# A change to a kernel

A Trainium2 kernel in raw Bass. Each change is traced through the code before it is run; then its result is given, and at the end why.

## The inputs

From the reference program:

~~~python
kernel_name = 'mk_prb_d2_jaxref_r8_6015a4'
~~~

The reference program's inputs, by name, type and shape:

~~~text
L0_attn_x: float32 [1, 2048, 128]
L0_attn_W: float32 [128]
L0_attn_U: float32 [128]
L0_attn_time_mix_k: float32 [1, 1, 128]
L0_attn_time_mix_v: float32 [1, 1, 128]
L0_attn_time_mix_r: float32 [1, 1, 128]
L0_attn_Wk: float32 [128, 128]
L0_attn_Wv: float32 [128, 128]
L0_attn_Wr: float32 [128, 128]
L0_attn_Wo: float32 [128, 128]
L0_ffn_wr: float32 [128, 8]
L0_ffn_br: float32 [8]
L0_ffn_w1: float32 [8, 128, 512]
L0_ffn_b1: float32 [8, 512]
L0_ffn_w2: float32 [8, 512, 128]
L0_ffn_b2: float32 [8, 128]
L1_attn_w_qkv: float32 [128, 384]
L1_attn_w_out: float32 [128, 128]
L1_ffn_W_r: float32 [128, 128]
L1_ffn_W_k: float32 [128, 128]
L1_ffn_W_v: float32 [128, 128]
L1_ffn_mu_r: float32 [128]
L1_ffn_mu_k: float32 [128]
~~~

## The kernel

This version passes the check below. Parts that the changes do not touch are left out, as marked.

~~~python
import concourse.bass as bass
from concourse import mybir
from contextlib import ExitStack
import math
def two_layer_kernel(nc: bass.Bass, x, vecs, w_t, router_w, router_b, expert_w1, expert_w2, expert_b1, expert_b2, w_qkv, w_out, out):
    fp32, bf16, fp16 = mybir.dt.float32, mybir.dt.bfloat16, mybir.dt.float16
    i32, u32 = mybir.dt.int32, mybir.dt.uint32
    ALU, ACT, AX = mybir.AluOpType, mybir.ActivationFunctionType, mybir.AxisListType
    P = 128
    T, C = x.shape[1], x.shape[2]
    NT = T // P
    CH = 512
    NC = T // CH
    TPC = CH // P
    E = router_w.shape[1]
    F = expert_w1.shape[2]
    NF = F // P
    RING = 3
# ... lines 19 to 21 left out
    XW = C + 4
    H, HD = 16, 8
    G, HG = 4, 4
# ... lines 25 to 27 left out
    SCALE = float(HD) ** -0.5
    UNIT = 2.0 ** 23
    SPLIT = (2.0 ** 12 * SCALE / math.log(2.0), 2.0 ** 11)
    NEG = -1e38
    KV, KM = NKT - 1, NKT - 2
# ... lines 33 to 42 left out
    EPS = 1e-5
    SAFE = 226.0
    x_t = x.rearrange("a (n p) c -> p (a n) c", p=P)
# ... lines 46 to 52 stand in the diff
    SHIFT = -0.5 * SCALE * UNIT / math.log(2.0) / (HD * KONE)
    wide_qk = nc.dram_tensor("wide_qk", (2, C, T), fp32, kind="Internal").ap()
    wide_y = nc.dram_tensor("wide_y", (C, T), fp32, kind="Internal").ap()
    ctx = ExitStack()
    with ctx:
        def sb(name, shape, dt=fp32):
            return ctx.enter_context(nc.sbuf_tensor(name, shape, dt))
        def sem(name):
            return ctx.enter_context(nc.semaphore(name))
        psum = ctx.enter_context(nc.psum_tensor("psum", [P, 8, CH], fp32))
        bank = [psum[:, i, :] for i in range(8)]
        xs = sb("xs", [P, NT, C])
        xn = sb("xn", [P, NT, XW])
        xnT = sb("xnT", [P, T + 1])
        buf_a = sb("buf_a", [P, T])
        buf_b = sb("buf_b", [P, T])
        ident = sb("ident", [P, P])
        ones = sb("ones", [P, P])
        before = sb("before", [P, P])
        vec = sb("vec", [P, 7])
        wts = sb("wts", [P, 7, C])
        mix = sb("mix", [P, 5, 2, C])
        wqkv = sb("wqkv", [P, 3 * C])
# ... lines 76 to 110 left out
        w2 = region_q[:, 0:E * F]
        w1 = region_q[:, E * F:E * F + RING * F].rearrange("p (s n) -> p s n", s=RING)
        dd = region_q[:, E * F + RING * F:E * F + RING * F + T]
        xr = buf_b[:, 0:RING * C].rearrange("p (s n) -> p s n", s=RING)
        ye = buf_b[:, RING * C:2 * RING * C].rearrange("p (s n) -> p s n", s=RING)
        row_id = buf_b[:, 2 * RING * C:2 * RING * C + MT].bitcast(u32)
        va32 = v_aug[:, :, :, :].rearrange("p n h d -> p (n h d)")
        hT = va32[:, 0:RING * F].rearrange("p (s n) -> p s n", s=RING)
# ... lines 119 to 125 stand in the diff
        best = sb("best", [P, NT])
        rev = sb("rev", [P, E])
        hot = sb("hot", [P, NT, E])
# ... lines 129 to 141 left out
        te = sb("te", [1, MT], i32)
        probe = sb("probe", [P, 1])
        decay = sb("decay", [P, 1])
        piece = wkv_in[:, 0:2 * T].bitcast(fp16).rearrange("p (s k t) -> p s k t", s=2, k=2)
        sq = wkv_in[:, 2 * T:2 * T + 2 * CH].bitcast(bf16).rearrange("p (r s t) -> p r s t", r=2, s=2)
# ... lines 147 to 152 left out
        headsel = sb("headsel", [P, 32], bf16)
        nmax = sb("nmax", [64, NC])
        nbest = sb("nbest", [64, 1])
        pairsum = sb("pairsum", [64, H])
        third = sb("third", [1, P])
        flagf = sb("flagf", [1, 1])
# ... lines 159 to 173 stand in the diff
        moe_out = [sem(f"moe_out{s}") for s in range(RING)]
        k_first_in = [sem(f"k_first_in{j}") for j in range(NC)]
        q_first_in, q_rest_in = sem("q_first_in"), sem("q_rest_in")
        k_in = [sem(f"k_in{g}") for g in range(G)]
        q_in = [sem(f"q_in{g}") for g in range(G)]
        wide_stored, wide_in, wide_shift_in, wide_packed = sem("wide_stored"), sem("wide_in"), sem("wide_shift_in"), sem("wide_packed")
        wide_y_in = sem("wide_y_in")
        y_packed = [sem(f"y_packed{i}") for i in range(2)]
        done_out = sem("done_out")
        def pairs_before(k):
            return 0 if k == 0 else 2 * NKT + (k - 1) * PAIRS
# ... lines 185 to 196 left out
        def _(sp):
            for j in range(NC):
                sp.dma_start(xs[:, TPC * j:TPC * (j + 1), :], x_t[:, TPC * j:TPC * (j + 1), :]).then_inc(x_in[j], 16)
# ... lines 200 to 202 left out
            sp.dma_start(wts[:, :, :], w_t.rearrange("p (m n) -> p m n", m=7)).then_inc(S["wts_in"], 16)
            sp.wait_ge(S["pad_ready"], 1)
            rt = routed.rearrange("(m p) c -> p m c", p=P)
# ... lines 206 to 212 stand in the diff
                sp.dma_start(wo_last[32 * h:32 * h + HD, :], w_out[C - HG * HD + HD * h:C - HG * HD + HD * (h + 1), :]).then_inc(S["wo_last_in"], 16)
            def load_w1(i, s):
                e = sp.value_load(te[0:1, bass.ds(i, 1)], min_val=0, max_val=E - 1)
                sp.dma_start(w1[:, s, :], expert_w1[bass.ds(e, 1), :, :].rearrange("a p n -> p (a n)")).then_inc(w1_in[s], 16)
            sp.wait_ge(S["slots_ready"], 1)
            for s in range(RING):
                load_w1(s, s)
            def load_rows(i, s):
                sp.dma_start(xr[:, s, :], routed[bass.ds(i * P, P), 0:C]).then_inc(rows_in[s], 16)
# ... lines 222 to 224 left out
            with nc.allow_non_contiguous_dma(reason="one word of each row"):
                sp.dma_start(row_id, rt[:, :, C].bitcast(u32)).then_inc(S["ids_in"], 16)
# ... lines 227 to 231 left out
                for s in range(RING):
                    reload(r * RING + s, s)
            for i in range(MT // RING * RING, MT):
# ... lines 235 to 241 stand in the diff
            for j in range(NC):
                sp.wait_ge(S["piece_ready"], 2 * j + 1)
                stack(1, 0, slice(CH * j, CH * (j + 1)), k_first_in[j])
                if j == 0:
                    sp.wait_ge(S["piece_ready"], 2)
                    stack(0, 0, slice(0, CH), q_first_in)
            sp.wait_ge(S["piece_ready"], 2 * NC)
            def pack(r, g):
                sp.wait_ge(S["y_ready"], r * G + g + 2)
                for h in range(HG):
                    sp.dma_start(yT[32 * g + HD * h:32 * g + HD * (h + 1), bass.ds(r * CH, CH)],
                                 y_g[32 * h:32 * h + HD, g % 2, :]).then_inc(y_packed[g % 2], 16)
            def store(j):
                sp.wait_ge(S["x1_ready"], NC + j + 1)
                sp.dma_start(out_t[:, TPC * j:TPC * (j + 1), :], xs[:, TPC * j:TPC * (j + 1), :]).then_inc(done_out, 16)
            def wide_attention():
                sp.wait_ge(S["wo_last_in"], 16 * HG)
                for i in range(2):
                    sp.wait_ge(y_packed[i], 16 * HG * 2 * (NQ - 1) + 16)
                sp.sem_inc(S["wide_clear"], 1)
# ... lines 262 to 266 left out
                sp.sem_inc(wide_packed, 16 * HG)
# ... lines 268 to 284 left out
            def last_block():
# ... lines 286 to 291 left out
                for half in range(2):
                    n = TPC * (NC - 1) + half * TPC // 2
                    sp.wait_ge(S["x1_ready"], 2 * NC + half)
                    sp.dma_start(out_t[:, n:n + TPC // 2, :], xs[:, n:n + TPC // 2, :]).then_inc(done_out, 16)
                sp.wait_ge(done_out, 16 * (NC + 1))
            for g in range(1, G):
                stack(1, g, slice(0, T), k_in[g])
                stack(0, g, slice(0, T), q_in[g])
                if g == 1:
                    stack(0, 0, slice(CH, T), q_rest_in)
            for s in range(2):
                sp.sem_inc(y_packed[s], 16)
            sp.wait_ge(S["flag_ready"], 1)
            wide = sp.value_load(flag[0:1, 0:1], min_val=0, max_val=1)
# ... lines 306 to 308 left out
            with sp.If(wide):
# ... lines 310 to 313 left out
        def _(pool):
            n = [0]
            def step(ins):
                n[0] += 1
                ins.then_inc(S["pool_step"], 1)
            def settle():
                pool.wait_ge(S["pool_step"], n[0])
# ... lines 321 to 333 stand in the diff
            step(pool.memset(xn[:, :, C + 1:XW], 0.0))
            settle()
            step(pool.affine_select(out=ident[:, :], in_=ones[:, :], compare_op=ALU.is_equal, fill=0.0,
                                    base=0, pattern=[[-1, P]], channel_multiplier=1))
            step(pool.affine_select(out=before[:, :], in_=ones[:, :], compare_op=ALU.is_gt, fill=0.0,
                                    base=0, pattern=[[1, P]], channel_multiplier=-1))
            settle()
            pool.sem_inc(S["ident_ready"], 1)
            def rsqrt(j):
                pool.wait_ge(S["ln_var"], j + 1)
                g = slice(TPC * (j % NC), TPC * (j % NC) + TPC)
# ... lines 345 to 347 left out
            step(pool.affine_select(out=headsel[:, :], in_=ones[:, 0:32], compare_op=ALU.is_ge, fill=0.0,
                                    base=0, pattern=[[-HD, 32]], channel_multiplier=1))
            step(pool.memset(third[:, :], 0.0))
            rsqrt(1)
            settle()
            step(pool.affine_select(out=headsel[:, :], in_=headsel[:, :], compare_op=ALU.is_ge, fill=0.0,
                                    base=HD - 1, pattern=[[HD, 32]], channel_multiplier=-1))
            step(pool.memset(third[0:1, 3::NB], SHIFT))
            rsqrt(2)
            step(pool.affine_select(out=pairsum[:, :], in_=ones[0:64, 0:H], compare_op=ALU.is_equal, fill=0.0,
                                    base=0, pattern=[[-1, H]], channel_multiplier=1))
            settle()
            step(pool.affine_select(out=pairsum[:, :], in_=pairsum[:, :], compare_op=ALU.not_equal, fill=1.0,
                                    base=-32, pattern=[[-1, H]], channel_multiplier=1))
# ... lines 362 to 382 left out
            for i in range(MT):
                pool.wait_ge(S["moe_y_ready"], i + 1)
                pool.indirect_dma_start(moe, bass.IndirectOffsetOnAxis(ap=row_id[:, i:i + 1], axis=0),
                                        ye[:, i % RING, :], None, bounds_check=T - 1, oob_is_err=False).then_inc(moe_out[i % RING], 16)
            pool.wait_ge(S["moe_y_mm"], MT)
            step(pool.memset(v_aug[:, :, :, HD:HD + 1], 1.0))
            settle()
            pool.sem_inc(S["v_ones"], 1)
            for j in range(NC, 2 * NC):
                rsqrt(j)
            def square(j):
                pool.wait_ge(S["relu_ready"], j + 1)
                c = slice(CH * j, CH * (j + 1))
                pool.tensor_tensor(buf_a[:, c], buf_a[:, c], buf_a[:, c], ALU.mult).then_inc(S["kact_ready"], 1)
# ... lines 397 to 399 left out
        def _(act):
            act.wait_ge(S["vec_in"], 16)
            act.activation(decay[:, :], vec[:, 0:1], ACT.Exp).then_inc(S["decay_exp"], 1)
            for j in range(NC):
                act.wait_ge(S["xT_mm"], j + 1)
                act.activation(xnT[:, 1 + CH * j:1 + CH * (j + 1)], bank[j % 2], ACT.Copy).then_inc(S["xT_ready"], 1)
            for j in range(NC):
                c = slice(CH * j, CH * (j + 1))
                act.wait_ge(S["k_mm"], j + 1)
                act.activation(kf[:, c], bank[2], ACT.Copy).then_inc(S["k_ready"], 1)
                act.wait_ge(S["v_mm"], j + 1)
# ... lines 411 to 416 stand in the diff
            act.wait_ge(S["wkv_args"], NC)
            act.activation(arg[:, NC - 1, :, :], arg[:, NC - 1, :, :], ACT.Exp).then_inc(S["wkv_exps"], 1)
            def copy_xT(i, s):
                act.wait_ge(S["moe_xT_mm"], i + 1)
                act.activation(xrT[:, s, :], bank[0][:, 0:P], ACT.Copy).then_inc(S["moe_xT_ready"], 1)
            def gelu(i, s):
                e = act.value_load(te[0:1, bass.ds(i, 1)], min_val=0, max_val=E - 1)
                act.wait_ge(S["moe_h_mm"], i + 1)
                for f in range(NF):
                    g = act.activation(hT[:, s, f * P:(f + 1) * P], bank[5 + s][:, f * P:(f + 1) * P], ACT.Gelu,
                                       bias=b1[:, bass.ds(e * NF + f, 1)])
                g.then_inc(S["moe_h_ready"], 1)
            def copy_y(i, s, before):
                act.wait_ge(S["moe_y_mm"], i + 1)
                if before is not None:
# ... lines 432 to 438 stand in the diff
            gelu(0, 0)
            for i in range(RING):
                copy_xT(i + 2, (i + 2) % RING)
# ... lines 442 to 455 left out
            def copy_turned(j):
                act.wait_ge(S["xT_mm"], NC + j + 1)
                act.activation(xnT[:, 1 + CH * j:1 + CH * (j + 1)], bank[j % 2], ACT.Copy).then_inc(S["xT_ready"], 1)
            def copy_v(j):
                act.wait_ge(S["v2_mm"], j + 1)
# ... lines 461 to 467 stand in the diff
                if 0 < j < NC - 1:
                    copy_turned(j + 1)
                c = slice(CH * j, CH * (j + 1))
                if j >= 2:
                    act.wait_ge(S["norm_mm"], 2 * (j - 1))
                for s, done in ((1, "k2_mm"), (0, "q_mm")):
                    act.wait_ge(S[done], j + 1)
                    act.activation(piece[:, s, 0, c], bank[2 + s], ACT.Copy, scale=SPLIT[s]).then_inc(S["high_ready"], 1)
                    act.activation(sq[:, j % 2, s, :], bank[2 + s], ACT.Square).then_inc(S["sq_ready"], 1)
# ... lines 477 to 485 stand in the diff
            def wide_attention():
                with act.Fori(0, G) as g:
                    with act.Fori(0, NQ) as r:
# ... lines 489 to 492 left out
            def exps(n):
                act.wait_ge(S["scores_mm"], n + 1)
                if n >= 8:
                    act.wait_ge(S["pv_mm"], products_at(n - 8) + 1)
# ... lines 497 to 504 stand in the diff
            with act.If(wide):
                wide_attention()
            with act.Else():
                for n in range(pairs_before((NQ - 1) * G), pairs_before(GROUPS)):
                    exps(n)
        @block.vector
        def _(dve):
            n = [0]
            def step(ins):
                n[0] += 1
                ins.then_inc(S["dve_step"], 1)
            def settle():
                dve.wait_ge(S["dve_step"], n[0])
            def tile_stats(j):
                for t in range(TPC * j, TPC * j + TPC):
                    step(dve.bn_stats(stats[:, t, :], xs[:, t, :]))
                settle()
                for t in range(TPC * j, TPC * j + TPC):
# ... lines 523 to 525 left out
                dve.tensor_scalar(veps[:, g], mv[:, g, 1], EPS, None, ALU.add).then_inc(S["ln_var"], 1)
# ... lines 527 to 593 left out
            dve.tensor_copy(slot[:, :], slotf[:, :]).then_inc(S["slots_ready"], 1)
# ... lines 595 to 607 left out
            for j in range(NC):
                c, prev = slice(CH * j, CH * (j + 1)), slice(CH * j + 1, CH * (j + 1) + 1)
                dve.wait_ge(S["wkv_exps"], j + 1)
                dve.wait_ge(S["v_ready"], j + 1)
                settle()
                step(dve.tensor_tensor(tmp, arg[:, j, 1, :], vf[:, c], ALU.mult))
                step(dve.tensor_tensor_scan(b_run[:, prev], arg[:, j, 0, :], arg[:, j, 1, :], b_run[:, CH * j:CH * j + 1], ALU.mult, ALU.add))
                settle()
                step(dve.tensor_tensor_scan(a_run[:, prev], arg[:, j, 0, :], tmp, a_run[:, CH * j:CH * j + 1], ALU.mult, ALU.add))
                settle()
                step(dve.tensor_tensor(tmp2, arg[:, j, 2, :], a_run[:, c], ALU.mult))
                step(dve.tensor_tensor(arg[:, j, 0, :], arg[:, j, 2, :], b_run[:, c], ALU.mult))
                step(dve.tensor_tensor(arg[:, j, 1, :], arg[:, j, 3, :], vf[:, c], ALU.mult))
                dve.wait_ge(S["e_ready"], j + 1)
                settle()
                step(dve.tensor_tensor(arg[:, j, 0, :], arg[:, j, 0, :], arg[:, j, 3, :], ALU.add))
                settle()
                step(dve.scalar_tensor_tensor(arg[:, j, 0, :], ef[:, c], 1.0, arg[:, j, 0, :], ALU.add, ALU.mult))
                step(dve.tensor_tensor(tmp2, tmp2, arg[:, j, 1, :], ALU.add))
# ... lines 627 to 629 left out
                dve.tensor_tensor(buf_a[:, c], tmp2, arg[:, j, 0, :], ALU.mult).then_inc(S["rwkv_ready"], 1)
            dve.wait_ge(S["rwkv_ready"], NC)
            step(dve.memset(k_stack[:, :, :], KONE))
            step(dve.memset(q_stack[:, :, :], 0.0))
# ... lines 634 to 643 stand in the diff
                dve.sem_inc(S["x1_ready"], 1)
                tile_stats(j)
                if j:
                    normalise(j - 1, 1)
# ... lines 648 to 677 stand in the diff
                for s in range(2):
                    dve.wait_ge(S["wide_mm"], s + 1)
                    dve.tensor_copy(region_q[:, s * T:(s + 1) * T], four).then_inc(S["wide_copied"], 1)
                dve.memset(k_aug[0:HD + 1, :, :], 1.0).then_inc(S["wide_ones"], 1)
                dve.sem_inc(S["wide_top"], 1)
                dve.sem_inc(S["wide_div"], 3)
                dve.sem_inc(S["wide_y"], 1)
                with dve.Fori(0, G) as g:
                    dve.wait_ge(S["wide_y"], g * NQ + 1)
                    dve.tensor_copy(wide_v, v_aug[:, :, bass.ds(g * HG, HG), :]).then_inc(S["wide_vs"], 1)
                    for t in range(NT):
                        for h in range(HG):
                            dve.wait_ge(S["wide_top_mm"], g * (NT * HG) + (t * HG + h + 1))
                            dve.tensor_reduce(top[:, t, h:h + 1], psum[:, 0:NC, :], AX.XY, ALU.max).then_inc(S["wide_top"], 1)
                    dve.wait_ge(S["wide_turn"], g + 1)
                    dve.tensor_scalar(wide_shift, psum[0:HG, NC:2 * NC, :].rearrange("h b t -> h (b t)"), -1.0, None, ALU.mult).then_inc(S["wide_shifts"], 1)
                    with dve.Fori(0, NQ) as r:
# ... lines 695 to 700 left out
                        dve.sem_inc(S["shuffle_turn"], 1)
# ... lines 702 to 709 left out
            def relu(j):
                dve.wait_ge(S["fk_mm"], j + 1)
                dve.tensor_scalar(buf_a[:, CH * j:CH * (j + 1)], bank[7 - j % 2], 0.0, None, ALU.max).then_inc(S["relu_ready"], 1)
# ... lines 713 to 718 left out
            def mixing_v(j):
                c = slice(CH * j, CH * (j + 1))
                dve.wait_ge(S["fkv_mm"], j + 1)
                settle()
                dve.tensor_tensor(buf_b[:, c], buf_b[:, c], bank[7 - j % 2], ALU.mult).then_inc(S["z_ready"], 1)
            def divide(r, g):
                n = r * G + g
                dve.wait_ge(S["pv_mm"], NKT * (n + 1))
                dve.wait_ge(S["div_step"], 2 * n + 1)
                dve.transpose(y_t, bank[6 + g % 2]).then_inc(S["acc_free"], 1)
                dve.wait_ge(S["acc_free"], n + 3)
                dve.reciprocal(y_den[:, :], y_t3[:, :, HD]).then_inc(S["div_step"], 1)
                dve.wait_ge(S["div_step"], 2 * n + 2)
                dve.wait_ge(S["y_ready"], n + 1)
                dve.tensor_tensor(y_z3[:, :, 0:HD], y_t3[:, :, 0:HD], y_den[:, :].unsqueeze(2).to_broadcast([P, CH // 32, HD]),
                                  ALU.mult).then_inc(S["div_step"], 1)
                dve.wait_ge(S["div_step"], 2 * n + 3)
                dve.wait_ge(y_packed[g % 2], r * (16 * HG * 2) + 16 * HG * (g // 2) + 16)
                dve.transpose(y_g[:, g % 2, :], y_z).then_inc(S["y_ready"], 1)
            def finish(j):
                xj = xs[:, TPC * j:TPC * (j + 1), :].rearrange("p n c -> p (n c)")
                dve.wait_ge(S["proj_mm"], j + 1)
                dve.tensor_tensor(xj, xj, bank[7 - j % 2], ALU.add).then_inc(S["x1_ready"], 1)
            dve.sem_inc(S["acc_free"], 2)
            dve.sem_inc(S["div_step"], 1)
            dve.sem_inc(S["y_ready"], 1)
            def copy_v(j):
                dve.wait_ge(S["v2_mm"], j + 1)
                dve.tensor_copy(v_aug[:, TPC * j:TPC * (j + 1), :, 0:HD],
                                bank[7].rearrange("p (t h d) -> p t h d", t=TPC, h=H)).then_inc(S["v_aug_ready"], 1)
            def v_read(k, t):
                c = t // 3
# ... lines 751 to 753 left out
                dve.tensor_scalar(v_bits[c][:, CH * (t % 3):CH * (t % 3 + 1)], bank[6 + k % 2], EXP_BIAS, 0.0,
                                  ALU.add, ALU.max).then_inc(S["v_read"], 1)
            def v_split(k, c):
                dve.wait_ge(S["v_read"], NV * (k - 1) + 3 * (c + 1))
                dve.wait_ge(S["v_done"], 2 * (k - 1) + c)
                step(dve.tensor_scalar(v_mant.bitcast(i32), v_bits[c], 0x7fffff, 0x3f800000, ALU.bitwise_and, ALU.bitwise_or))
                settle()
                step(dve.tensor_scalar(v_bits[c], v_bits[c], 0x7f800000, None, ALU.bitwise_and))
            def v_term(i):
                settle()
                step(dve.scalar_tensor_tensor(v_sum, v_sum if i else v_mant, EXP_POLY[i], v_mant, ALU.add, ALU.mult))
            def v_scale(k, c):
# ... lines 766 to 768 left out
                dve.scalar_tensor_tensor(v_exp[k % 2][c], v_sum, EXP_POLY[3], v_bits[c].bitcast(fp32), ALU.add, ALU.mult).then_inc(S["v_done"], 1)
# ... lines 770 to 827 left out
            wide = dve.value_load(flag[0:1, 0:1], min_val=0, max_val=1)
# ... lines 829 to 832 left out
            def last_block():
# ... lines 834 to 841 left out
                for half in range(2):
# ... lines 843 to 848 left out
                    dve.tensor_tensor(y_z3[:, blocks, 0:HD], y_t3[:, blocks, 0:HD], y_den[:, blocks].unsqueeze(2).to_broadcast([P, CH // 64, HD]),
                                      ALU.mult).then_inc(S["tail_step"], 1)
                    dve.wait_ge(S["tail_step"], k + 3)
                    dve.transpose(y_g[:, 1, c], y_z[:, c]).then_inc(S["tail_step"], 1)
                for half in range(2):
                    n = TPC * (NC - 1) + half * TPC // 2
                    dve.wait_ge(S["proj_mm"], NC + half)
                    dve.tensor_tensor(xs[:, n:n + TPC // 2, :], xs[:, n:n + TPC // 2, :],
                                      psum[:, half * TPC // 2:(half + 1) * TPC // 2, 0:C], ALU.add).then_inc(S["x1_ready"], 1)
            with dve.If(wide):
# ... lines 859 to 862 left out
        def _(pe):
            pe.wait_ge(S["ident_ready"], 1)
            def transposes(j, turn):
                pe.wait_ge(S["xn_ready"], turn * NC + j + 1)
                if j >= 2:
                    pe.wait_ge(S["xT_ready"], turn * NC + j - 1)
                for t in range(TPC):
                    mm = pe.transpose(bank[j % 2][:, P * t:P * (t + 1)], xn[:, TPC * j + t, 0:C], ident[:, :])
                mm.then_inc(S["xT_mm"], 1)
            def router(j):
                pe.wait_ge(S["xT_ready"], j + 1)
# ... lines 874 to 882 stand in the diff
            for j in range(NC):
                if j + 1 < NC:
                    transposes(j + 1, 0)
                if j < 2:
                    fill(3)
# ... lines 888 to 890 left out
                mm = router(j)
            mm.then_inc(S["router_mm"], 1)
            def mixed(b, w, j, done, freed):
                if j:
                    pe.wait_ge(freed, j)
                pe.matmul(bank[b], mix[:, w, 0, :], xnT[:, 1 + CH * j:1 + CH * (j + 1)], start=True, stop=False)
                pe.matmul(bank[b], mix[:, w, 1, :], xnT[:, CH * j:CH * (j + 1)], start=False, stop=True).then_inc(done, 1)
            pe.wait_ge(S["mix_ready"], 3)
            for j in range(NC):
                mixed(2, 0, j, S["k_mm"], S["k_ready"])
                if j == 0:
                    pe.wait_ge(S["hot_ready"], 1)
# ... lines 903 to 910 stand in the diff
                    pe.wait_ge(S["moe_xT_ready"], i)
                pe.transpose(bank[0][:, 0:P], xr[:, s, :], ident[:, :]).then_inc(S["moe_xT_mm"], 1)
            def up(i, s, fills):
                pe.wait_ge(w1_in[s], 16 * fills)
                pe.wait_ge(S["moe_xT_ready"], i + 1)
                for f in range(NF):
                    mm = pe.matmul(bank[5 + s][:, P * f:P * (f + 1)], w1[:, s, P * f:P * (f + 1)], xrT[:, s, :], start=True, stop=True)
                mm.then_inc(S["moe_h_mm"], 1)
            def down(i, s, free=True):
                e = pe.value_load(te[0:1, bass.ds(i, 1)], min_val=0, max_val=E - 1)
                if free:
# ... lines 922 to 931 stand in the diff
            turn_x(1, 1, 1)
            up(0, 0, 1)
            for i in range(RING):
# ... lines 935 to 943 left out
            for i in range(RING * RUN, MT):
                if i + 2 < MT:
                    turn_x(i + 2, (i + 2) % RING, (i + 2) // RING + 1)
                if i + 1 < MT:
# ... lines 948 to 974 stand in the diff
            transposes(0, 1)
            for j in range(NC):
                if 0 < j < NC - 1:
                    transposes(j + 1, 1)
                pe.wait_ge(S["xT_ready"], NC + j + 1)
                c = slice(1 + CH * j, 1 + CH * (j + 1))
# ... lines 981 to 986 stand in the diff
                if j == 0:
                    transposes(1, 1)
# ... lines 989 to 1000 stand in the diff
                for s in range(2):
                    if s:
                        pe.wait_ge(S["wide_copied"], s)
                    for j in range(NC):
                        mm = pe.matmul(bank[j], wqkv[:, s * C:(s + 1) * C], xnT[:, 1 + CH * j:1 + CH * (j + 1)], start=True, stop=True)
                    mm.then_inc(S["wide_mm"], 1)
                pe.wait_ge(S["wide_copied"], 2)
                pe.sem_inc(S["wide_pv"], 1)
                pe.sem_inc(S["wide_exp"], 1)
                with pe.Fori(0, G) as g:
                    pe.wait_ge(wide_in, g * 32 + 32)
                    pe.wait_ge(S["wide_y"], g * NQ + 1)
                    for t in range(NT):
                        for h in range(HG):
                            pe.wait_ge(S["wide_top"], g * (NT * HG) + (t * HG + h + 1))
                            pe.sem_inc(S["wide_pe"], 1)
                            for b in range(NC):
                                mm = pe.matmul(bank[b], q_aug[0:HD, h, t * P:(t + 1) * P], k_aug[0:HD, h, CH * b:CH * (b + 1)], start=True, stop=True)
                            mm.then_inc(S["wide_top_mm"], 1)
                    pe.wait_ge(S["wide_top"], g * (NT * HG) + (NT * HG + 1))
                    for t in range(NT):
                        mm = pe.transpose(bank[NC + t // TPC][0:HG, P * (t % TPC):P * (t % TPC + 1)], top[:, t, :], ident[:, :])
                    mm.then_inc(S["wide_turn"], 1)
# ... lines 1024 to 1026 left out
                    pe.sem_inc(S["wide_pe"], 1)
                    with pe.Fori(0, NQ) as r:
                        for kt in range(NKT):
                            n = g * (NQ * NKT) + r * NKT + kt
                            pe.wait_ge(S["wide_exp"], n + 1)
                            pe.sem_inc(S["wide_pe"], 1)
                            for h in range(HG):
                                mm = pe.matmul(bank[h], k_aug[0:HD + 1, h, P * kt:P * (kt + 1)], q_aug[0:HD + 1, h, bass.ds(r * CH, CH)], start=True, stop=True)
                            mm.then_inc(S["wide_scores"], 1)
# ... lines 1036 to 1038 left out
                            for h in range(HG):
                                mm = pe.matmul(bank[6][32 * h:32 * h + HD + 1, :], wide_v[:, kt, h, :], wide_probs[:, h, :],
                                               start=(kt == 0), stop=(kt == NKT - 1))
                            mm.then_inc(S["wide_pv"], 1)
                pe.wait_ge(wide_y_in, 16)
                for j in range(NC):
# ... lines 1045 to 1050 stand in the diff
                    if r == 0:
                        pe.wait_ge(S["relu_ready"], g + 1)
                    if r == 1:
# ... lines 1054 to 1056 left out
                    if r == 3:
                        pe.wait_ge(S["x1_ready"], NC + g + 1)
# ... lines 1059 to 1061 left out
            def attend(k, kt):
                n = pairs_before(k) + 2 * kt
                if k == 0 and kt == 0:
                    pe.wait_ge(S["v_aug_ready"], 2)
                if k == 0 and kt == 2 * TPC:
                    pe.wait_ge(S["v_aug_ready"], 3)
                if k == 0 and kt == 3 * TPC:
                    pe.wait_ge(S["v_aug_ready"], 4)
# ... lines 1070 to 1072 left out
                for h in range(HG):
                    mm = value(k, kt, h, pair_probs[:, (2 * n + h) % 16, :])
                mm.then_inc(S["pv_mm"], 1)
            def attend_v(k):
                pe.wait_ge(S["v_done"], 2 * k)
                for t in range(HG):
                    kt, h = VTILES[t]
                    mm = value(k, kt, h, v_exp[k % 2][t // 3][:, CH * (t % 3):CH * (t % 3 + 1)])
                mm.then_inc(S["pv_mm"], 1)
            def attend_mixed(k):
# ... lines 1083 to 1087 left out
                for h in range(2, HG):
                    mm = value(k, KM, h, pair_probs[:, (2 * n + h - 2) % 16, :])
# ... lines 1090 to 1109 left out
            def scores(n):
# ... lines 1111 to 1119 left out
                for h in range(2 * half, 2 * half + 2):
                    mm = score(k, kt, h, 2 * (n % 3) + h % 2)
                mm.then_inc(S["scores_mm"], 1)
            def project_tile(b, j, t):
                k = TPC * j + t
                pe.matmul(bank[b][:, P * t:P * (t + 1)], yT[:, P * k:P * (k + 1)], wo1[:, :], start=True, stop=False)
                mm = pe.matmul(bank[b][:, P * t:P * (t + 1)], buf_b[:, P * k:P * (k + 1)], ident[:, :], start=False, stop=True)
                if t == TPC - 1:
                    mm.then_inc(S["proj_mm"], 1)
# ... lines 1129 to 1131 left out
            def mix_half(b, w, j, half, done):
                if half == 0:
                    pe.matmul(bank[b], mix[:, w, 0, :], xnT[:, 1 + CH * j:1 + CH * (j + 1)], start=True, stop=False)
                else:
                    pe.matmul(bank[b], mix[:, w, 1, :], xnT[:, CH * j:CH * (j + 1)], start=False, stop=True).then_inc(done, 1)
            def channel_mix(k, i):
# ... lines 1138 to 1145 left out
                if r == 2 and i == 0:
                    pe.wait_ge(S["kact_ready"], g + 1)
                    pe.matmul(bank[b], wts[:, 6, :], buf_a[:, CH * g:CH * (g + 1)], start=True, stop=True).then_inc(S["fkv_mm"], 1)
# ... lines 1149 to 1151 left out
                            pe.wait_ge(y_packed[s], 16 * HG * 2 * (g + 1) + 16)
                    for t in ((0,), (1, 2), (3,))[i]:
                        project_tile(b, g, t)
# ... lines 1155 to 1161 stand in the diff
                v_units = V_UNITS if k else V_FIRST
                if k + 1 < GROUPS:
                    if u in v_units:
# ... lines 1165 to 1170 left out
            def group(k):
                units = NKT - 2 if k else NKT
                for kt in range(units):
                    for n in range(pairs_before(k) + 2 * kt + 2, pairs_before(k) + 2 * kt + 4):
                        if n < pairs_before(GROUPS):
# ... lines 1176 to 1178 left out
                if k:
                    if k + 1 < GROUPS:
                        scores(pairs_before(k + 1) + 1)
                    attend_mixed(k)
            def last_block():
# ... lines 1184 to 1187 left out
                pe.wait_ge(S["exps_done"], pairs_before(GROUPS))
# ... lines 1189 to 1194 left out
                for half in range(2):
                    pe.wait_ge(S["tail_step"], 4 * half + 4)
                    for t in range(half * TPC // 2, (half + 1) * TPC // 2):
                        mm = pe.matmul(bank[t][:, 0:C], y_g[:, 1, P * t:P * (t + 1)], wo_last[:, :], start=False, stop=True)
# ... lines 1199 to 1202 left out
            wide = pe.value_load(flag[0:1, 0:1], min_val=0, max_val=1)
# ... lines 1204 to 1210 left out
def kernel(**inputs):
# ... lines 1212 to 1221 left out
    w1, b1, w2 = a["L0_ffn_w1"], a["L0_ffn_b1"], a["L0_ffn_w2"]
# ... lines 1223 to 1238 left out
~~~

## The check

Each version is built for the chip and then run in the instruction-level simulator with its race detector on. The run must end, and the outputs must be finite and agree with the reference within bounds. A version can fail by a data race, a semaphore race, a deadlock, NaN or inf, wrong values, a read of memory that it has not written, or a refusal by the build. The simulator fills memory that was never written with NaN and refuses most reads of bytes that still belong to an earlier tile. The race detector takes semaphore waits and drains, with what follows from them, as order. Queue order serves between TensorE's matmuls and transposes, except in the row-tile case below; on another engine it does not order a compute instruction's write after an earlier compute instruction's read, whatever the distance. It also counts as data races, when nothing orders them, two engines on one PSUM bank and 32-partition quadrant, reads included; two matmuls from different row tiles of one tiling mode into one bank and quadrant; and two Pool instructions in which different Q7 cores both read or both write the same 16 partitions, the cores being counted from each operand's start partition. A wait on an engine's compute instruction covers its earlier compute instructions. Most reads of SBUF or PSUM bytes last written under another tensor's name are refused, padding included.

## Change 1, to the kernel above

~~~diff
--- before.py
+++ after.py
@@ -46,7 +46,7 @@
     out_t = out.rearrange("a (n p) c -> p (a n) c", p=P)
     routed = nc.dram_tensor("routed", (ROWS, XW), fp32, kind="Internal").ap()
     moe = nc.dram_tensor("moe", (T, C), fp32, kind="Internal").ap()
-    moe_t = moe.rearrange("(n p) c -> p n c", p=P)
+    moe_t = moe.rearrange("(p n) c -> p n c", n=NT)
     NB = 4
     HR = NB * HD
     KONE = 2.0 ** 15
@@ -119,7 +119,8 @@
         xrT = va32[:, RING * F:RING * (F + P)].rearrange("p (s n) -> p s n", s=RING)
         b1 = sb("b1", [P, E * NF])
         spare = sb("spare", [P, E * C])
-        b2 = spare[0:1, :]
+        b2 = spare[0:TPC * E, 0:TPC * C]
+        hotT = spare[0:TPC * E, TPC * C:TPC * C + NC * P]
         rb = sb("rb", [P, E])
         rw = sb("rw", [P, E])
         score = sb("score", [P, NT, E])
@@ -159,15 +160,16 @@
         flag = sb("flag", [1, 1], i32)
         shift = sb("shift", [P, 1])
         names = """vec_in wts_in wq_in const_in routed_padded pool_step dve_step ident_ready decay_exp mix_ready ln_var ln_rstd xn_ready
-            xT_mm xT_ready router_mm hot_ready prefix_mm slots_ready k_mm v_mm r_mm k_ready v_ready e_ready
+            xT_mm xT_ready router_mm hot_ready prefix_mm hot_mm hot_turned bias_in slots_ready k_mm v_mm r_mm k_ready v_ready e_ready
             wkv_args wkv_exps rwkv_ready scattered scatter_near moe_xT_mm moe_xT_ready moe_h_mm moe_h_ready
-            moe_y_mm moe_y_ready shuffle_turn moe_in experts_in wo_last_in probed pad_ready v_ones ids_in attn_mm x1_ready
-            q_mm k2_mm v2_mm high_ready piece_ready sq_ready norm_mm norms_read flag_mm flag_ready shift_mm shifted v_aug_ready
+            moe_y_mm moe_y_ready shuffle_turn experts_in wo_last_in probed pad_ready v_ones ids_in attn_mm x1_ready
+            q_mm k2_mm v2_mm high_ready piece_ready sq_ready norm_mm norms_read flag_mm bound_ready flag_ready shift_mm shifted v_aug_ready
             norms_set fk_mm fr_mm fkv_mm relu_ready kact_ready fe_ready z_ready
             wide_clear wide_mm wide_copied wide_ones wide_vs wide_pe wide_top_mm wide_top wide_turn wide_shifts
             wide_scores wide_exp wide_pv wide_div wide_y wide_done
             v_scores v_read v_done scores_mm exps_done pv_mm acc_free tail_step div_step y_ready proj_mm""".split()
         S = {n: sem(n) for n in names}
+        moe_in = [sem(f"moe_in{j}") for j in range(NC)]
         x_in = [sem(f"x_in{j}") for j in range(NC)]
         w1_in = [sem(f"w1_in{s}") for s in range(RING)]
         rows_in = [sem(f"rows_in{s}") for s in range(RING)]
@@ -206,7 +208,8 @@
             sp.dma_start(rt, pad[:, :].unsqueeze(1).to_broadcast([P, MT, XW])).then_inc(S["routed_padded"], 16)
             sp.dma_start(w2.rearrange("p (e n) -> p e n", e=E), expert_w2.rearrange("e p n -> p e n")).then_inc(S["experts_in"], 16)
             sp.dma_start(b1[:, :], expert_b1).then_inc(S["experts_in"], 16)
-            sp.dma_start(b2, expert_b2).then_inc(S["experts_in"], 16)
+            for t in range(TPC):
+                sp.dma_start(b2[E * t:E * (t + 1), C * t:C * (t + 1)], expert_b2.rearrange("a (e c) -> (a e) c", e=E)).then_inc(S["bias_in"], 16)
             sp.dma_start(wqkv[:, :], w_qkv).then_inc(S["wq_in"], 16)
             sp.dma_start(wo1[:, :], w_out).then_inc(S["wq_in"], 16)
             for h in range(HG):
@@ -235,7 +238,9 @@
                 reload(i, i % RING)
             for s in range(RING):
                 sp.wait_ge(moe_out[s], 16 * len(range(s, MT, RING)))
-            sp.dma_start(buf_b.rearrange("p (n c) -> p n c", n=NT), moe_t).then_inc(S["moe_in"], 16)
+            for j in range(NC):
+                sp.dma_start(buf_b[:, CH * j:CH * (j + 1)].rearrange("p (n c) -> p n c", n=TPC),
+                             moe_t[:, TPC * j:TPC * (j + 1), :]).then_inc(moe_in[j], 16)
             def stack(s, g, c, done):
                 for b, k in ((0, 0), (1, s), (2, 1 - s)):
                     sp.dma_start(stacks[s][b::NB, g, c], piece[HG * HD * g:HG * HD * (g + 1), s, k, c]).then_inc(done, 16)
@@ -321,13 +326,14 @@
             step(pool.memset(pad[:, :], 0.0))
             step(pool.memset(wo_last[:, :], 0.0))
             step(pool.memset(y_z, 0.0))
+            step(pool.memset(b2, 0.0))
             settle()
             step(pool.memset(pad[:, C:C + 1].bitcast(i32), T))
             settle()
             pool.sem_inc(S["pad_ready"], 1)
             step(pool.memset(ones[:, :], 1.0))
             step(pool.memset(halves[:, :], -0.5))
-            step(pool.iota(xn[:, :, C:C + 1].bitcast(i32), pattern=[[P, NT]], base=0, channel_multiplier=1))
+            step(pool.iota(xn[:, :, C:C + 1].bitcast(i32), pattern=[[1, NT]], base=0, channel_multiplier=NT))
             step(pool.iota(rev[:, :], pattern=[[-1, E]], base=E, channel_multiplier=0, allow_small_or_imprecise_dtypes=True))
             step(pool.iota(full[:, :], pattern=[[P, NT]], base=0, channel_multiplier=0, allow_small_or_imprecise_dtypes=True))
             step(pool.iota(tidx[:, :], pattern=[[1, MT]], base=0, channel_multiplier=0, allow_small_or_imprecise_dtypes=True))
@@ -411,6 +417,9 @@
                 act.activation(vf[:, c], bank[3], ACT.Copy).then_inc(S["v_ready"], 1)
                 act.wait_ge(S["r_mm"], j + 1)
                 act.activation(ef[:, c], bank[4], ACT.Exp, scale=-1.0).then_inc(S["e_ready"], 1)
+                if j == 0:
+                    act.wait_ge(S["hot_mm"], 1)
+                    act.activation(hotT, bank[5][0:TPC * E, :], ACT.Copy).then_inc(S["hot_turned"], 1)
                 if j >= 1:
                     act.wait_ge(S["wkv_args"], j)
                     act.activation(arg[:, j - 1, :, :], arg[:, j - 1, :, :], ACT.Exp).then_inc(S["wkv_exps"], 1)
@@ -432,7 +441,7 @@
                     act.wait_ge(moe_out[s], before * 16)
                 act.activation(ye[:, s, :], bank[1][:, 0:C], ACT.Copy).then_inc(S["moe_y_ready"], 1)
             act.activation(probe[:, :], decay[:, :], ACT.Gelu).then_inc(S["probed"], 1)
-            act.wait_ge(S["experts_in"], 48)
+            act.wait_ge(S["experts_in"], 32)
             act.wait_ge(S["slots_ready"], 1)
             copy_xT(0, 0)
             copy_xT(1, 1)
@@ -461,7 +470,7 @@
                 if j == 0:
                     act.wait_ge(S["v_ones"], 1)
                 act.activation(v_aug[:, TPC * j:TPC * (j + 1), :, 0:HD],
-                               bank[(4, 6)[j]].rearrange("p (t h d) -> p t h d", t=TPC, h=H), ACT.Copy).then_inc(S["v_aug_ready"], 1)
+                               bank[(4, 7)[j]].rearrange("p (t h d) -> p t h d", t=TPC, h=H), ACT.Copy).then_inc(S["v_aug_ready"], 1)
             act.activation(probe[:, :], decay[:, :], ACT.Exp).then_inc(S["probed"], 1)
             copy_turned(0)
             for j in range(NC):
@@ -477,9 +486,8 @@
                 if j == 0:
                     copy_turned(1)
                     copy_v(0)
-            copy_v(1)
-            act.wait_ge(S["flag_ready"], 1)
-            wide = act.value_load(flag[0:1, 0:1], min_val=0, max_val=1)
+                if j == 1:
+                    copy_v(1)
             def exp_r(j):
                 act.wait_ge(S["fr_mm"], j + 1)
                 act.activation(buf_b[:, CH * j:CH * (j + 1)], bank[7 - j % 2], ACT.Exp, scale=-1.0).then_inc(S["fe_ready"], 1)
@@ -497,8 +505,12 @@
                 b = 2 * (n % 3)
                 act.activation(pair_probs[:, 2 * (n % 8):2 * (n % 8) + 2, :], psum[:, b:b + 2, :], ACT.Exp,
                                scale=math.log(2.0) / UNIT).then_inc(S["exps_done"], 1)
+            for n in range(4):
+                exps(n)
+            act.wait_ge(S["flag_ready"], 1)
+            wide = act.value_load(flag[0:1, 0:1], min_val=0, max_val=1)
             for k in range((NQ - 1) * G):
-                for n in range(pairs_before(k), pairs_before(k + 1)):
+                for n in range(pairs_before(k) if k else 4, pairs_before(k + 1)):
                     exps(n)
                     if k // G == 1 and n == pairs_before(k + 1) - 2:
                         exp_r(k % G)
@@ -634,10 +646,10 @@
             for j in range(NC):
                 xj = xs[:, TPC * j:TPC * (j + 1), :].rearrange("p n c -> p (n c)")
                 dve.wait_ge(S["attn_mm"], j + 1)
-                step(dve.tensor_tensor(xj, xj, bank[4 + j], ALU.add))
-            dve.wait_ge(S["moe_in"], 16)
+                step(dve.tensor_tensor(xj, xj, bank[2 + j], ALU.add))
             for j in range(NC):
                 xj = xs[:, TPC * j:TPC * (j + 1), :].rearrange("p n c -> p (n c)")
+                dve.wait_ge(moe_in[j], 16)
                 settle()
                 step(dve.tensor_tensor(xj, xj, buf_b[:, CH * j:CH * (j + 1)], ALU.add))
                 settle()
@@ -648,30 +660,44 @@
             normalise(NC - 1, 1)
             def norm_max(j):
                 dve.wait_ge(S["norm_mm"], 2 * j + 2)
-                dve.tensor_reduce(nmax[:, j:j + 1], bank[5 + j % 3][0:64, :], AX.X, ALU.max).then_inc(S["norms_read"], 1)
-            for j in range(NC):
-                for s in (1, 0):
-                    c = slice(CH * j, CH * (j + 1))
-                    dve.wait_ge(S["high_ready"], 2 * j + 2 - s)
-                    dve.wait_ge(S["sq_ready"], 2 * j + 2 - s)
-                    dve.scalar_tensor_tensor(piece[:, s, 1, c], bank[2 + s], SPLIT[s], piece[:, s, 0, c],
-                                             ALU.mult, ALU.subtract).then_inc(S["piece_ready"], 1)
-                if j:
-                    norm_max(j - 1)
-            norm_max(NC - 1)
-            dve.wait_ge(S["norms_read"], NC)
-            dve.tensor_reduce(nbest[:, :], nmax[:, :], AX.X, ALU.max).then_inc(S["norms_set"], 1)
+                dve.tensor_reduce(nmax[:, j:j + 1], bank[(5, 6, 7, 6)[j]][0:64, :], AX.X, ALU.max).then_inc(S["norms_read"], 1)
+            def norm_best(n):
+                dve.wait_ge(S["norms_read"], n)
+                dve.tensor_reduce(nbest[:, :], nmax[:, 0:n], AX.X, ALU.max).then_inc(S["norms_set"], 1)
+            def low_piece(j, s):
+                c = slice(CH * j, CH * (j + 1))
+                dve.wait_ge(S["high_ready"], 2 * j + 2 - s)
+                dve.wait_ge(S["sq_ready"], 2 * j + 2 - s)
+                dve.scalar_tensor_tensor(piece[:, s, 1, c], bank[2 + s], SPLIT[s], piece[:, s, 0, c],
+                                         ALU.mult, ALU.subtract).then_inc(S["piece_ready"], 1)
+            low_piece(0, 1)
+            low_piece(0, 0)
+            low_piece(1, 1)
+            low_piece(1, 0)
+            norm_max(0)
+            norm_best(1)
+            low_piece(2, 1)
             dve.wait_ge(S["flag_mm"], 1)
-            step(dve.tensor_reduce(flagf[:, :], bank[1][0:1, 0:H], AX.X, ALU.max))
-            settle()
-            dve.tensor_scalar(flag[:, :], flagf[:, :], SAFE, None, ALU.is_gt).then_inc(S["flag_ready"], 1)
+            dve.tensor_reduce(flagf[:, :], bank[4][0:1, 0:H], AX.X, ALU.max).then_inc(S["bound_ready"], 1)
+            low_piece(2, 0)
+            norm_max(1)
+            low_piece(3, 1)
             dve.wait_ge(S["shift_mm"], 1)
-            step(dve.tensor_copy(shift[:, :], bank[1][:, P:P + 1]))
+            step(dve.tensor_copy(shift[:, :], bank[4][:, P:P + 1]))
+            low_piece(3, 0)
             def shift_rows(g, c):
                 settle()
                 dve.tensor_scalar(q_stack[:, g, c], q_stack[:, g, c], shift[:, 0:1], None, ALU.add).then_inc(S["shifted"], 1)
             dve.wait_ge(q_first_in, 16 * (NB - 1))
             shift_rows(0, slice(0, CH))
+            norm_max(2)
+            norm_max(3)
+            norm_best(NC)
+            dve.wait_ge(S["flag_mm"], 2)
+            dve.wait_ge(S["shift_mm"], 1)
+            step(dve.tensor_reduce(flagf[:, :], bank[7][0:1, 0:H], AX.X, ALU.max))
+            settle()
+            dve.tensor_scalar(flag[:, :], flagf[:, :], SAFE, None, ALU.is_gt).then_inc(S["flag_ready"], 1)
             def wide_attention():
                 four = psum[:, 0:NC, :].rearrange("p b t -> p (b t)")
                 dve.wait_ge(S["wide_clear"], 1)
@@ -874,9 +900,9 @@
                 for t in range(TPC * j, TPC * (j + 1)):
                     mm = pe.matmul(bank[5][:, E * t:E * (t + 1)], xnT[:, 1 + P * t:1 + P * (t + 1)], rw[:, :], start=True, stop=True)
                 return mm
-            def fill(n):
+            def fill(n, b=7):
                 for _ in range(n):
-                    pe.matmul(bank[7][:, 0:P], ones[:, :], ones[:, :], start=True, stop=True)
+                    pe.matmul(bank[b][:, 0:P], ones[:, :], ones[:, :], start=True, stop=True)
             fill(8)
             transposes(0, 0)
             fill(4)
@@ -903,8 +929,18 @@
                     hot_f = hot[:, :, :].rearrange("p t e -> p (t e)")
                     pe.matmul(bank[6][:, 0:NT * E], before[:, :], hot_f, start=True, stop=True)
                     pe.matmul(bank[7][:, 0:NT * E], ones[:, :], hot_f, start=True, stop=True).then_inc(S["prefix_mm"], 1)
+                    for i in range(NC):
+                        mm = pe.transpose(bank[5][0:TPC * E, P * i:P * (i + 1)], hot_f[:, TPC * E * i:TPC * E * (i + 1)], ident[:, :])
+                    mm.then_inc(S["hot_mm"], 1)
                 mixed(3, 1, j, S["v_mm"], S["v_ready"])
                 mixed(4, 2, j, S["r_mm"], S["e_ready"])
+            def expert_bias(j):
+                pe.matmul(bank[2 + j], hotT[:, P * j:P * (j + 1)], b2, start=True, stop=False)
+            pe.wait_ge(S["hot_turned"], 1)
+            pe.wait_ge(S["bias_in"], 16 * TPC)
+            for j, read in ((0, "k_ready"), (1, "v_ready"), (2, "e_ready")):
+                pe.wait_ge(S[read], NC)
+                expert_bias(j)
             def turn_x(i, s, fills, free=True):
                 pe.wait_ge(rows_in[s], 16 * fills)
                 if free:
@@ -922,10 +958,10 @@
                     pe.wait_ge(S["moe_y_ready"], i)
                 pe.wait_ge(S["moe_h_ready"], i + 1)
                 for f in range(NF):
-                    pe.matmul(bank[1][:, 0:C], hT[:, s, P * f:P * (f + 1)], w2[:, bass.ds(e * F + C * f, C)], start=(f == 0), stop=False)
-                pe.matmul(bank[1][:, 0:C], ones[0:1, :], b2[0:1, bass.ds(e * C, C)], start=False, stop=True).then_inc(S["moe_y_mm"], 1)
+                    mm = pe.matmul(bank[1][:, 0:C], hT[:, s, P * f:P * (f + 1)], w2[:, bass.ds(e * F + C * f, C)], start=(f == 0), stop=(f == NF - 1))
+                mm.then_inc(S["moe_y_mm"], 1)
             pe.wait_ge(S["slots_ready"], 1)
-            pe.wait_ge(S["experts_in"], 48)
+            pe.wait_ge(S["experts_in"], 32)
             pe.wait_ge(S["scatter_near"], 1)
             fill(10)
             turn_x(0, 0, 1, False)
@@ -948,27 +984,32 @@
                     up(i + 1, (i + 1) % RING, (i + 1) // RING + 1)
                 down(i, i % RING)
             for j in range(NC):
+                if j == NC - 1:
+                    expert_bias(j)
                 pe.wait_ge(S["rwkv_ready"], j + 1)
                 for t in range(TPC):
                     k = TPC * j + t
-                    mm = pe.matmul(bank[4 + j][:, P * t:P * (t + 1)], buf_a[:, P * k:P * (k + 1)], wts[:, 3, :], start=True, stop=True)
+                    mm = pe.matmul(bank[2 + j][:, P * t:P * (t + 1)], buf_a[:, P * k:P * (k + 1)], wts[:, 3, :], start=False, stop=(t == TPC - 1))
                 mm.then_inc(S["attn_mm"], 1)
             pe.wait_ge(S["wq_in"], 32)
+            def bound(b=4):
+                pe.wait_ge(S["norms_set"], 1 if b == 4 else 2)
+                pe.matmul(bank[b][0:1, 0:H], nbest[:, :], pairsum[:, :], start=True, stop=True).then_inc(S["flag_mm"], 1)
             def norms(j):
                 pe.wait_ge(S["sq_ready"], 2 * j + 2)
-                if j >= NC - 1:
-                    pe.wait_ge(S["norms_read"], j - 2)
+                if j == 2:
+                    pe.wait_ge(S["v_aug_ready"], 2)
+                if j == 3:
+                    pe.wait_ge(S["norms_read"], 2)
                 for s in range(2):
-                    pe.matmul(bank[5 + j % 3][32 * s:32 * s + 32, :], headsel[:, :], sq[:, j % 2, s, :], start=True, stop=True).then_inc(S["norm_mm"], 1)
+                    pe.matmul(bank[(5, 6, 7, 6)[j]][32 * s:32 * s + 32, :], headsel[:, :], sq[:, j % 2, s, :], start=True, stop=True).then_inc(S["norm_mm"], 1)
             def value_tiles(j, tiles):
                 for t in tiles:
                     k = TPC * j + t
-                    mm = pe.matmul(bank[(4, 6, 7, 7)[j]][:, P * t:P * (t + 1)], xnT[:, 1 + P * k:1 + P * (k + 1)], wqkv[:, 2 * C:3 * C], start=True, stop=True)
+                    mm = pe.matmul(bank[4 if j == 0 else 7][:, P * t:P * (t + 1)], xnT[:, 1 + P * k:1 + P * (k + 1)], wqkv[:, 2 * C:3 * C], start=True, stop=True)
                 if tiles[-1] == TPC - 1:
                     mm.then_inc(S["v2_mm"], 1)
             def values(j):
-                if j == 1:
-                    pe.wait_ge(S["norms_read"], 2)
                 value_tiles(j, range(TPC))
             pe.wait_ge(S["ln_var"], NC + 1)
             fill(8)
@@ -981,6 +1022,9 @@
                 if j:
                     pe.wait_ge(S["piece_ready"], 2 * j - 1)
                 pe.matmul(bank[3], wqkv[:, C:2 * C], xnT[:, c], start=True, stop=True).then_inc(S["k2_mm"], 1)
+                if j == NC - 1:
+                    pe.wait_ge(S["bound_ready"], 1)
+                    pe.matmul(bank[4][:, P:P + 1], third[:, :], flagf[:, :], start=True, stop=True).then_inc(S["shift_mm"], 1)
                 if j:
                     pe.wait_ge(S["piece_ready"], 2 * j)
                 pe.matmul(bank[2], wqkv[:, 0:C], xnT[:, c], start=True, stop=True).then_inc(S["q_mm"], 1)
@@ -989,12 +1033,12 @@
                     values(0)
                 else:
                     norms(j - 1)
+                if j == 1:
+                    values(1)
+                if j == 2:
+                    pe.wait_ge(S["v_aug_ready"], 1)
+                    bound()
             norms(NC - 1)
-            values(1)
-            pe.wait_ge(S["norms_set"], 1)
-            pe.matmul(bank[1][0:1, 0:H], nbest[:, :], pairsum[:, :], start=True, stop=True).then_inc(S["flag_mm"], 1)
-            pe.wait_ge(S["flag_ready"], 1)
-            pe.matmul(bank[1][:, P:P + 1], third[:, :], flagf[:, :], start=True, stop=True).then_inc(S["shift_mm"], 1)
             def wide_attention():
                 pe.wait_ge(S["exps_done"], pairs_before((NQ - 1) * G))
                 pe.wait_ge(S["acc_free"], (NQ - 1) * G + 2)
@@ -1045,6 +1089,8 @@
                     project(j, j)
             def acc_ready(k):
                 pe.wait_ge(S["acc_free"], k + 1)
+                if k == 0:
+                    pe.wait_ge(S["norms_read"], NC)
                 if k:
                     pe.wait_ge(S["v_read"], NV * k)
                     r, g = divmod(k - 1, G)
@@ -1155,7 +1201,8 @@
             def extras(k, u):
                 if k == 0 and 1 <= u <= TPC:
                     if u == 1:
-                        pe.wait_ge(S["norms_read"], 3)
+                        bound(7)
+                        pe.wait_ge(S["flag_ready"], 1)
                     if u == 3:
                         pe.wait_ge(S["v_aug_ready"], 3)
                     value_tiles(2 + (u - 1) // 2, (0, 1) if u % 2 else (2, 3))
~~~

### Trace

1. The hunks, in order.
 - `moe_t` becomes "(p n) c".
 - `b2` becomes `spare[0:TPC*E, 0:TPC*C]`, and `hotT` is the columns after it.
 - New semaphores: hot_mm, hot_turned, bias_in, bound_ready and a `moe_in` list.
 - SP: four bias DMAs, and four loads of `moe` into `buf_b`.
 - Pool: a memset of `b2` and a new row iota.
 - ACT: a copy of bank 5 into `hotT`, the experts_in wait at 32, `copy_v(1)` from bank 7 inside the loop, and `exps(0..3)` before flag_ready.
 - DVE: attention sums from banks 2..5, a wait per `moe_in[j]`, and a new order of low_piece, norm_max, bound and shift.
 - PE: `fill` gains b, hot transposes into bank 5, `expert_bias`, `down` without bias, attention accumulating onto the bias, norms in banks 5, 6, 7, 6, bounds in banks 4 and 7, and extras/acc_ready waits.

2. Shapes. C=128, NT=16, NC=TPC=4. `spare` has E*C columns and `hotT` ends at column 1024, so E must be at least 8, and by the inputs it is 8. The printed views `w2`, `w1` and `dd` use `region_q` up to E*F+3F+T, which gives no contradiction. Then `b2` is [32,512] and `hotT` is [32,512]. `hot_f` is [128,128], and slice i (32 columns) transposes to bank 5 [0:32, 128i:128i+128]. `hotT` row 8t+e, column 128j+p is hot of tile 4j+t. `b2[8t+e, 128t+c]` is the bias. The product with N=512 is the bias of each token's expert, laid out as `bank[2+j]` is later read. K is 32 on both operands, from partition 0. Legal.

3. Are the zeros of `b2` written before the DMAs? The memset is followed by `settle()` and then by `sem_inc(pad_ready)`; SP waits on pad_ready first. The four DMAs write disjoint 8-partition blocks and PE waits for 64. Closed. `hotT` is written by ACT and PE waits on hot_turned. Other views of `spare`, if any, are in lines left out.

4. Row ids. The iota gives n + 16p for xn[p,n]. The scatter writes moe row 16p+n, and `moe_t[p,n]` reads that row. The four loads take n = 4j..4j+3 into columns 512j onwards. Pad rows keep id T and are dropped by bounds_check. All four loads follow the full moe_out waits, so ye, xr and row_id are finished with. Values hold.

5. Bank 5 transposes. Router scores are read from bank 5 by DVE, and hot derives from them before hot_ready, which PE waits on. ACT reads bank 5 after hot_mm. The next PE write there is `up(0,0,..)`, after the hot_turned wait. Can ACT block? At j=0 PE issues k, prefix, hot, v, r; ACT consumes k, v, r and then hot. No cycle. The transposes read `hot` after the matmul that increments prefix_mm. Whether DVE rewrites `hot` after prefix_mm lies in the left-out lines 527 to 593; no printed line does.

6. Bias groups. Bank 2 is started after k_ready 4, bank 3 after v_ready 4 and bank 4 after e_ready 4, so all ACT reads of them are over. MoE uses banks 0, 1, 5, 6, 7, and `fill(10)` uses 7. Bank 5 starts at j=3, after every `down` has waited moe_h_ready, so gelu has read it. The start=True matmul covers all 512 columns, so the PSUM bits are set; four start=False matmuls then add, as the Trainium skill's PSUM page states. No other start touches these banks in between. The K=32 matmul and the K=128 ones both begin at row 0 and are not two row tiles of one mode. stop only on t=3 has no effect by that page.

7. experts_in now receives two DMAs, 32, and both waits say 32. `down` puts its increment on the last f, with stop there. Nothing is left short.

8. DVE adds banks 2..5 after attn_mm, then waits `moe_in[j]` and settles. xn_ready for turn 1 comes later, so PE's k and q matmuls in banks 3 and 2, values(0) in 4 and norms(0) in 5 follow those reads. `fill(8)` is in the idle bank 7.

9. The q/k loop by hand.
 - j=0: k, q, transposes(1,1), values(0) in bank 4. ACT: k, q, turned(1), copy_v(0).
 - j=1: piece_ready 1 then 2, norms(0) in 5, values(1) in 7. DVE does pieces 1..4, then norm_max(0) and norms_set 1.
 - j=2: piece_ready 3 then 4, norms(1) in 6, v_aug_ready 1, `bound()` in 4, giving flag_mm 1. ACT needs norm_mm 2 and has it. DVE gives piece 5 and waits flag_mm 1, which needs only piece 4 and norms_set 1. It then gives bound_ready, piece 6 and norm_max(1) with norm_mm 4.
 - j=3: PE waits piece 5, does k, waits bound_ready, does shift_mm, waits piece 6, does q. DVE's low_piece(3,1) needs that k, then shift_mm, then low_piece(3,0) needs q. norms(2) in 7 waits v_aug_ready 2, and norms(3) in 6 waits norms_read 2.
 No cycle anywhere.

10. Bank 4: ACT's copy precedes bound (v_aug_ready 1), DVE's flagf read precedes the shift matmul (bound_ready), and DVE copies column 128 after shift_mm. Could `scores(2)` in banks 4, 5 catch that copy? The rows read by scores are shifted by `shift_rows(0)`, after `settle()`; the scores' waits are left out, but q_stack was modified in place before too and needs the shifted wait. That increment covers the copy and both low_piece(3) reads of banks 2 and 3. ACT's readers of those banks precede the pieces.

11. Rewrites. `norm_best(NC)` overwrites nbest after DVE waited flag_mm 1. The second flagf reduce waits shift_mm 1, so PE has read it, and that chain also orders the two DVE writes. norm_max(1) writes nmax column 1, not the column read before.

12. Start of attention: `exps(0..3)` precede ACT's flag_ready wait. flag_ready needs flag_mm 2, which PE issues in extras(0,1). Before it PE issues scores up to 5 and attend of kt 0, at most kt 1. Those need exps 0..3 only. acc_ready(0) needs norms_read 4, which DVE reaches after q_first_in and norm_mm 8, all earlier. Then norms_set 2, bound(7), DVE's flag, flag_ready, and value_tiles(2) in bank 7. Four exps suffice whichever order the left-out lines use. ACT then resumes at n=4 without repeating one.

13. Bank 7: ACT's copy_v(1), then norms(2) after v_aug_ready 2, the norm_max(2) read covered by norms_set 2, the bound read covered by flag_ready, then value tiles. Bank 6: norms(1) read before norms(3), and norms(3)'s read before the accumulator by norms_read 4. v_aug_ready counts 1 and 2 come from ACT before DVE can give 3, since norms(2) waits for 2 first.

14. Values of the shift. It now comes from the first 512 tokens only. It is one constant over all scores and cancels in the softmax. With the full bound at most 226, q·k·SCALE is within about 40 and the shift is between -40 and 0 or so, since the squared-norm sum bounds 2|q·k|. The exponent stays within about -80 to 40: finite in fp32, no overflow. The flag still tests all tokens.

15. Weighing. The semaphore total stays near 140, against the 256 on the core, of which some are reserved. The riskiest new access is the transpose of `hot` after prefix_mm, whose rival lines are unseen; next comes the early bank 4 shift read, closed by shift_rows' `settle()` and its increment. The printed lines show no fault. The forecast is a pass.

Verdict before the run: it passes the check (chance of passing: 80 in 100).

### Result

The version deadlocked.

~~~text
DeadlockException: Deadlock detected!
simulate(): machine quiescent with 9 timeline(s) still parked — deadlock:
  Core 0: PE waits for DVE, DVE waits for PE.
  The program has branches, so an instruction said to be still to come may never run.
  Core 0: PE is stuck at I-5046 (EventSemaphore, just before kernel.py:1106): acc_free (Sem192) is 0 and must be >= 1. DVE I-3097 (EventSemaphore, just before kernel.py:773) would add 2, but comes 3 instructions after I-3093, where DVE is stuck; 15 more instructions would add to it.
  Core 0: DVE is stuck at I-3093 (EventSemaphore, just before kernel.py:698): flag_mm (Sem156) is 1 and must be >= 2. PE I-5058 (Matmult, kernel.py:997) would add 1, but comes 9 instructions after I-5046, where PE is stuck.
  Core 0: PL is stuck at I-791 (TensorTensor, kernel.py:402): relu_ready (Sem166) is 0 and must be >= 1. DVE I-3156 (TensorScalarPtr, kernel.py:738) would add 1, but comes 37 instructions after I-3093, where DVE is stuck; 3 more instructions would add to it.
  Core 0: SP is stuck at I-302 (TensorLoad, kernel.py:310): flag_ready (Sem158) is 0 and must be >= 1. DVE I-3096 (TensorScalarPtr, kernel.py:700) would add 1, but comes 2 instructions after I-3093, where DVE is stuck.
  Core 0: ACT is stuck at I-1271 (TensorLoad, kernel.py:511): flag_ready (Sem158) is 0 and must be >= 1. DVE I-3096 (TensorScalarPtr, k
~~~

## Trying a fix

PE is stuck at acc_free, which is 0 and must be >= 1; DVE is stuck at flag_mm, which is 1 and must be >= 2. The PE wait is `pe.wait_ge(S["acc_free"], k + 1)` in `acc_ready(0)`. Its first count comes from `dve.sem_inc(S["acc_free"], 2)`, which DVE issues after the flag block, 3 instructions past its stop. The second `flag_mm` comes from `bound(7)` in `extras`, 9 instructions past PE's stop. Each side waits for the other. The change set this off by placing `bound(7)` inside attention while DVE waits with `dve.wait_ge(S["flag_mm"], 2)` before the seed. SP and ACT wait only for the flag. A repair must give the seed before that DVE wait. Moving it keeps every total and leaves `bound(7)` overlapped with attention. The ACT line of the message is cut.

~~~diff
--- before.py
+++ after.py
@@ -694,4 +694,5 @@
             norm_max(3)
             norm_best(NC)
+            dve.sem_inc(S["acc_free"], 2)
             dve.wait_ge(S["flag_mm"], 2)
             dve.wait_ge(S["shift_mm"], 1)
@@ -766,5 +767,4 @@
                 dve.wait_ge(S["proj_mm"], j + 1)
                 dve.tensor_tensor(xj, xj, bank[7 - j % 2], ALU.add).then_inc(S["x1_ready"], 1)
-            dve.sem_inc(S["acc_free"], 2)
             dve.sem_inc(S["div_step"], 1)
             dve.sem_inc(S["y_ready"], 1)
~~~

With the seed given first, PE passes `acc_ready(0)`, reaches `bound(7)` and frees DVE. Bank 6 stays guarded by `norms_read` at NC, and bank 7 by the `flag_ready` wait before its value tiles. The count of `acc_free` is unchanged, so `divide` still sees n + 3. The remaining risk is a wait in left-out attention lines on other late DVE work, or a race that the deadlock hid; both look unlikely. Chance of passing: 82 in 100.

The patched version passed the check.

The run confirms that giving `acc_free` its 2 before the second `flag_mm` wait removes the cycle; no race or second deadlock shows behind it. The patched version was not run on a chip. It cures the fault, adds no wait and gives up no part of the change: `bound(7)` stays inside attention. `div_step` and `y_ready` are still seeded after the flag, and the run shows that neither needs moving. The sentence "A repair must give the seed before that DVE wait" is too strict: issuing `bound(7)` before PE's first `acc_free` wait would also break this cycle.

## Why change 1 failed

The deciding rule shows in the message: an engine blocked on a semaphore does not reach its later increments, even a plain `sem_inc` that needs no data. Before the change the late seed was safe, because DVE's only `flag_mm` wait was for 1 and PE issued that matmul before its attention code. A chip would hang too, since the Trainium skill's page on debugging hangs names unsatisfiable semaphore waits as a cause.

The trace in hindsight. Step 12 went wrong. It treated "acc_ready(0) needs norms_read 4" as the whole condition and never tested the unchanged `acc_free` wait just above it in `acc_ready`. Its own text has PE issue the attend of kt 0 before `bound(7)`, so looking up where DVE gives the first `acc_free` would have shown the cycle. It followed `norms_read`, `norms_set`, `flag_mm` and `flag_ready` but left out the accumulator's initial credits. Step 9's "No cycle anywhere" holds for the q/k loop only. Step 15 ranked memory accesses and never weighed the moved `flag_mm` producer; its sentence "The printed lines show no fault" was false, because both waits and the late `sem_inc` are printed.

To carry over. When a producer is moved behind waits on its engine, list every semaphore in those waits, including unchanged ones, and check that every increment they count, an initial `sem_inc` credit included, can be given without first waiting, directly or through another engine, for that producer.
